# A change to a kernel

A Trainium2 kernel in Tile for eight cores. Each change is traced through the code before it is run; then its result is given, and at the end why.

## The inputs

From the reference program:

~~~python
kernel_name = 'mk_hybrid_d1_jaxref_r8_21788d'
~~~

The reference program's inputs, by name, type and shape, before any split over the cores:

~~~text
L0_attn_a_x: bfloat16 [2, 1024, 256]
L0_attn_a_wq: bfloat16 [256, 256]
L0_attn_a_wk: bfloat16 [256, 64]
L0_attn_a_wv: bfloat16 [256, 64]
L0_attn_a_wo: bfloat16 [256, 256]
L0_attn_b_Wq: bfloat16 [256, 256]
L0_attn_b_bq: bfloat16 [256]
L0_attn_b_Wk: bfloat16 [256, 256]
L0_attn_b_bk: bfloat16 [256]
L0_attn_b_Wv: bfloat16 [256, 256]
L0_attn_b_bv: bfloat16 [256]
L0_attn_b_Wo: bfloat16 [256, 256]
L0_attn_b_bo: bfloat16 [256]
L0_ffn_w_gate_up: bfloat16 [2048, 256]
L0_ffn_w_down: bfloat16 [256, 1024]
~~~

## The kernel

This version passes the check below. Parts that the changes do not touch are left out, as marked.

~~~python
# ... lines 1 to 4 stand in the diff
import concourse.tile as tile
from concourse import mybir
BF = mybir.dt.bfloat16
F32 = mybir.dt.float32
F16 = mybir.dt.float16
ACTF = mybir.ActivationFunctionType
ALU = mybir.AluOpType
AX = mybir.AxisListType
# ... lines 13 to 23 stand in the diff
    return out, off
def _f16(a):
    return np.ascontiguousarray(a).astype(np.float16)
def _tables():
    freq = 10000.0 ** (-(np.arange(4) * (2.0 / 8)))
    row = np.arange(128) % 32
    d, quad = row // 4, row % 4
    sign = np.where(d % 2 == 0, -1.0, 1.0)
# ... lines 32 to 36 left out
    mask = np.zeros((4, 128, 288))
    kap = np.arange(128)
    tau = np.arange(128) % 32
    kb = 4 * (kap % 32) + kap // 32
    for i in range(4):
        percore[i] = tab(4.0 * np.arange(256) + i, quad >= 2)
        mask[i, :, 0:128] = np.where(kap[None] <= 4 * tau[:, None] + i, 0, NEG)
        mask[i, :, 128:256] = np.where(kb[None] <= 4 * tau[:, None] + i, 0, NEG)
        mask[i, :, 256:288] = tau[:, None] == np.arange(32)[None]
# ... lines 46 to 48 left out
    return _f16(tk), _f16(percore), mask.astype(ml_dtypes.bfloat16), qtok.astype(np.float32), _f16(ktok)
class Side:
    def __init__(self, gen):
        self.gen, self.over = gen, False
    def step(self):
        if not self.over:
            self.over = next(self.gen, self) is self
    def drain(self):
        while not self.over:
            self.step()
# ... lines 59 to 62 left out
class _Kernel:
    def __init__(self, tc, ins, outs):
        self.tc, self.nc, self.ins, self.out = tc, tc.nc, ins, outs[0]
    def run(self):
        tc, nc = self.tc, self.nc
        with (
            tc.sbuf_pool(name="const", bufs=1) as cp,
            tc.sbuf_pool(name="work", bufs=2) as wp,
            tc.psum_pool(name="ps", bufs=1) as pp,
            tc.tile_pool(name="dram", bufs=1, space=bass.MemoryType.DRAM) as dp,
            nc.allow_non_contiguous_dma(reason="small bias loads"),
        ):
            self.cp, self.wp, self.pp, self.dp = cp, wp, pp, dp
            self.loads()
            self.acc = pp.tile([128, 2, 256], F32, name="acc", tag="acc", bufs=1)
            nc.vector.memset(self.acc[:], 0.0)
            self.nacc = 0
            self.pend = []
            self.done = 0
            with tc.manual_schedule(engines={mybir.EngineType.PE, mybir.EngineType.DVE, mybir.EngineType.Activation, mybir.EngineType.Pool}):
                self.body()
    def drive(self, main, side):
# ... lines 85 to 97 stand in the diff
        self.tail_b()
    def take(self, name):
        return lambda: getattr(self, name)
    def loads(self):
        nc, cp, ins = self.nc, self.cp, self.ins
        tk_np, pc_np, mk_np, qt_np, kt_np = _tables()
        mk_d = nc.inline_tensor(mk_np, "masks")
        qt_d = nc.inline_tensor(qt_np, "qtok")
# ... lines 106 to 114 left out
        self.x_all = cp.tile([128, 8, 256], BF, name="x_all")
        xv = x[0].rearrange("(j p) d -> p j d", p=128)
        self.w3 = cp.tile([128, 2, 384], BF, name="w3")
        self.xT = cp.tile([128, 2, 1024], BF, name="xT")
        self.tk = cp.tile([128, 1024], F16, name="tk")
        self.pc = cp.tile([128, 256], F16, name="pc")
        self.mk = cp.tile([128, 288], BF, name="mk")
        self.ident = cp.tile([128, 128], F16, name="ident")
# ... lines 123 to 127 left out
        self.identb = cp.tile([128, 128], BF, name="identb")
# ... lines 129 to 143 left out
        self.half = cp.tile([128, 8], F32, name="half")
        nc.vector.memset(self.half[:], -0.5)
        self.vauga = cp.tile([128, 8, 8, 32], BF, name="vauga")
        nc.vector.memset(self.vauga[:, :, :, 8:32], 1.0)
        warm = self.pp.tile([128, 128], F32, name="warm", tag="s", bufs=3)
        for _ in range(60):
# ... lines 150 to 152 left out
        self.one = cp.tile([128, 1], BF, name="one")
# ... lines 154 to 160 left out
        self.on = [cp.tile([128, 16, 32], F16, name=f"on{k}") for k in range(2)]
        self.bqk = cp.tile([128, 2, 4], BF, name="bqk")
        self.bvc = cp.tile([128, 4], BF, name="bvc")
        self.wox = cp.tile([128, 8, 256], BF, name="wox")
        for t in (self.wox, *self.on, self.bqk, self.bvc):
            nc.gpsimd.memset(t[:], 0.0)
        self.KTb = [cp.tile([128, 2, 512], F16, name=f"KTb{a}") for a in range(2)]
        self.hB = [cp.tile([128, 2, 512], F16, name=f"hB{a}") for a in range(2)]
        self.OTb = cp.tile([128, 4, 256], F16, name="OTb")
        self.vaugb = cp.tile([128, 8, 16, 32], BF, name="vaugb")
# ... lines 171 to 175 left out
        self.wgu = cp.tile([128, 2, 2048], BF, name="wgu")
        nc.sync.dma_start_transpose(out=self.wgu[:], in_=ins["L0_ffn_w_gate_up"][:])
        self.wd = cp.tile([128, 8, 256], BF, name="wd")
        nc.sync.dma_start_transpose(out=self.wd[:], in_=ins["L0_ffn_w_down"][:])
        self.wkb, self.wvb = (cp.tile([128, 2, 256], BF, name=n) for n in ("wkb", "wvb"))
        nc.sync.dma_start_transpose(out=self.wkb[:], in_=ins["L0_attn_b_Wk"][:])
        nc.sync.dma_start_transpose(out=self.wvb[:], in_=ins["L0_attn_b_Wv"][:])
        self.wqb = cp.tile([128, 2, 512], BF, name="wqb")
# ... lines 184 to 200 left out
        self.wob = cp.tile([128, 4, 256], BF, name="wob")
# ... lines 202 to 216 left out
        nc.sync.dma_start(out=self.qtok[:], in_=qt_d[bass.ds(i, 1)].rearrange("o p a -> (o p) a"))
        self.ktok = cp.tile([128, 2, 1024], F16, name="ktok_sb")
        for st in range(2):
            nc.sync.dma_start(out=self.ktok[:, st], in_=kt_d[st].partition_broadcast(128))
        self.bo = cp.tile([128, 256], BF, name="bo")
        nc.sync.dma_start(out=self.bo[:], in_=ins["L0_attn_b_bo"][:].partition_broadcast(128))
    def ybank(self, shape, name):
        return self.pp.tile(shape, F32, name=name, tag="y", bufs=1)
    def slot(self, shape, dt=F32, name="s"):
        return self.pp.tile(shape, dt, name=name, tag="s", bufs=3)
    def heat(self, n):
        ps = self.slot([128, 512], F32, "heat")
        for _ in range(n):
            self.nc.tensor.matmul(ps[:], self.zero[:, 0:128], self.zero[:, 0:512], start=True, stop=True)
    def ln(self, src, tag, act=False):
        nc, wp = self.nc, self.wp
        st = wp.tile([128, 6], F32, name="st" + tag, bufs=1)
        mv = wp.tile([128, 2], F32, name="mv" + tag, bufs=1)
        rs = wp.tile([128, 2], F32, name="rs" + tag, bufs=1)
        h = wp.tile([128, 256], F16, name="h" + tag, bufs=1)
        nc.vector.bn_stats(st[:], src)
        nc.vector.bn_aggr(mv[:], st[:])
        nc.gpsimd.tensor_scalar(rs[:, 0:1], mv[:, 1:2], 1e-5, None, ALU.add)
        nc.gpsimd.tensor_tensor(rs[:, 0:1], rs[:, 0:1], self.half[:, 0:1], ALU.pow)
        if act:
            nc.gpsimd.tensor_scalar(rs[:, 1:2], mv[:, 0:1], rs[:, 0:1], -1.0, ALU.mult, ALU.mult)
        yield
        if act:
            nc.scalar.activation(h[:], src, ACTF.Identity, bias=rs[:, 1:2], scale=rs[:, 0:1])
        else:
            nc.vector.tensor_scalar(h[:], src, mv[:, 0:1], rs[:, 0:1], ALU.subtract, ALU.mult)
        return h
    def turn(self, dst, h):
        nc = self.nc
        ps = self.slot([128, 2, 128], F16, "tp")
# ... lines 252 to 268 stand in the diff
                nc = self.nc
                nc.tensor.matmul(
                    self.acc[32 * g : 32 * g + 32, k % 2, 160:256],
                    self.zero[:, 0:32],
                    self.zero[:, 0:96],
                    start=False,
                    stop=False,
                    skip_group_check=True,
                )
    def flush(self):
        while self.pend:
            self.pv(*self.pend.pop(0))
    def scores(self, part, t, b, kt, qt, mask, scale):
        nc, wp = self.nc, self.wp
        lo, hi = PARTS[part]
        pcs, W = pieces(part, b)
        ps = [self.slot([128, 2, 512]) for _ in range(2)]
        for j, off, q0, w in pcs:
            diag = 32 * j >= lo
            for g in range(4) if diag else ():
                nc.tensor.matmul(
                    ps[g // 2][:, g % 2, off : off + 32],
                    mask[32 * g : 32 * g + 32],
                    self.mk[32 * g : 32 * g + 32, 256:288],
                    start=True,
                    stop=False,
                    skip_group_check=True,
                )
            for g in range(4):
                nc.tensor.matmul(
                    ps[g // 2][:, g % 2, off : off + w],
                    kt(g, t, j),
                    qt[32 * g : 32 * g + 32, t, q0:],
                    start=not diag,
                    stop=True,
                    skip_group_check=True,
# ... lines 305 to 312 stand in the diff
        nc, wp = self.nc, self.wp
        lo, hi = PARTS[part]
        nq = hi - lo
        acc = self.acc[:, half]
        jl = hi // 32 - 1
        pcs, W = pieces(part, b)
        for j, off, q0, w in pcs:
            for g in range(4):
                nc.tensor.matmul(
# ... lines 322 to 328 stand in the diff
        self.warm(1)
        if last and t % 2:
            self.normalize(part, t, hd, ot)
    def normalize(self, part, t, hd, ot):
        nc, wp = self.nc, self.wp
        lo, hi = PARTS[part]
        nq = hi - lo
        nb = nq // 32
        tr = wp.tile([128, 2 * nb, 32], F32, name="tr", tag=f"tr{part}")
        for k in range(2):
            nc.vector.transpose(
                tr[:, nb * k : nb * k + nb].rearrange("p a b -> p (a b)"), self.acc[:, k, 0:nq]
            )
        rl = tr[:, :, hd + 1 : hd + 2]
        nc.vector.reciprocal(rl, tr[:, :, hd : hd + 1])
        on = self.on[t // 2 % 2]
        nc.vector.tensor_tensor(
            on[:, 0 : 2 * nb, 0:hd], tr[:, :, 0:hd], rl.to_broadcast([128, 2 * nb, hd]), ALU.mult
        )
        for k in range(2):
            nc.vector.transpose(
                ot[:, t - 1 + k, lo:hi], on[:, nb * k : nb * k + nb].rearrange("p a b -> p (a b)")
            )
        acc = self.racc[:, hd // 16].rearrange("p (b two) -> p b two", two=2)
        nc.gpsimd.tensor_tensor(acc, acc, tr[:, :, hd : hd + 2], ALU.add)
        self.done += 2
    def check(self):
        nc, wp = self.nc, self.wp
# ... lines 357 to 366 stand in the diff
        nc.tensor.matmul(
            self.yo[:].rearrange("p a n -> p (a n)"), self.zero[:, 0:128], self.zero[:, 0:512],
            start=True, stop=False, skip_group_check=True,
        )
        with tc.For_i(0, 2, 1) as a:
            mask = wp.tile([128, 1024], F32, name="smask", bufs=1)
            nc.vector.tensor_scalar(mask[:], self.ktok[:, stage], self.qtok[:, bass.ds(a, 1)], NEG, ALU.is_gt, ALU.mult)
            with tc.For_i(0, 2, 1) as L, tc.For_i(0, T // 2, 1) as s:
                t = L * (T // 2) + s
                o4 = wp.tile([128, 128], F16, name="so4", bufs=1)
                with tc.For_i(0, 4, 1) as g:
                    q = wp.tile([128, 128], F16, name="sq", bufs=1)
                    nc.vector.tensor_scalar(
                        q[:],
                        Q[:, bass.ds(t, 1), bass.ds(a * 128, 128)].rearrange("p o q -> p (o q)"),
                        self.gm[:, bass.ds(g, 1)],
                        None,
                        ALU.mult,
                    )
                    ps = self.slot([128, 1024], F32, "ss")
                    for h in range(2):
                        nc.tensor.matmul(ps[:, 512 * h : 512 * h + 512], q[:], K(L, h), start=True, stop=True)
                    sm = wp.tile([128, 1024], F32, name="sm", bufs=1)
                    nc.vector.tensor_tensor(sm[:], ps[:], mask[:], ALU.add)
                    mx = wp.tile([128, 1], F32, name="mx", bufs=1)
                    nc.vector.reduce_max(mx[:], sm[:], axis=AX.X)
                    nc.vector.tensor_scalar(mx[:], mx[:], -scale, None, ALU.mult)
                    p = wp.tile([128, 1024], BF, name="sp", bufs=1)
                    nc.scalar.activation(p[:], sm[:], ACTF.Exp, scale=scale, bias=mx[:])
                    tp = self.slot([128, 8, 128], BF, "stp")
                    for j in range(8):
                        nc.tensor.transpose(tp[:, j], p[:, 128 * j : 128 * j + 128], self.identb[:])
                    pT = wp.tile([128, 8, 128], BF, name="spT", bufs=1)
                    nc.vector.tensor_copy(pT[:], tp[:])
                    po = self.slot([128, 32], F32, "spo")
                    for j in range(8):
                        nc.tensor.matmul(
                            po[:],
                            pT[:, j],
                            vaug[:, j, bass.ds(kv_of(L, s, g), 1)].rearrange("p o d -> p (o d)"),
# ... lines 407 to 409 left out
                    r = wp.tile([128, 1], F32, name="sr", bufs=1)
                    nc.vector.reciprocal(r[:], po[:, hd : hd + 1])
                    nc.vector.tensor_scalar(o4[:, bass.ds(32 * g, 32)], po[:], r[:], None, ALU.mult)
                to = self.slot([128, 128], F16, "sto")
                nc.tensor.transpose(to[:], o4[:], self.ident[:])
                ot = wp.tile([128, 128], F16, name="sot", bufs=1)
                nc.vector.tensor_copy(ot[:], to[:])
                nc.tensor.matmul(
                    self.yo[:, bass.ds(a, 1)].rearrange("p o n -> p (o n)"),
                    ot[:],
                    w[:, bass.ds(t, 1)].rearrange("p o n -> p (o n)"),
                    start=False,
# ... lines 422 to 449 stand in the diff
            self.nc.tensor.matmul(
                self.yo[:, a],
                ot[:, t, 128 * a : 128 * a + 128],
                w[:, t],
                start=(t == 0),
# ... lines 455 to 494 stand in the diff
            ps = gu[a, st] = self.slot([128, 2, 512], F32, "gu")
            for k in range(2):
                for m in range(4):
                    o = 1024 * k + 128 * (4 * st + m)
                    for c in range(2):
                        nc.tensor.matmul(
                            ps[:, k, 128 * m : 128 * m + 128],
                            self.wgu[:, c, o : o + 128],
                            hT[:, a, c],
                            start=(c == 0),
                            stop=(c == 1),
# ... lines 506 to 568 stand in the diff
        cm = self.slot([128, 384])
        for c in range(2):
            nc.tensor.matmul(cm[:], self.ones[:], self.w3[:, c], start=(c == 0), stop=(c == 1))
        wck = cp.tile([128, 2, 128], F16, name="wck")
        wcq = cp.tile([128, 2, 256], F16, name="wcq")
        def stats(a, b):
            mv = wp.tile([128, b - a, 2], F32, name="mvx", tag=f"mvx{a}", bufs=1)
            st = wp.tile([128, b - a, 6], F32, name="stx", tag=f"stx{a}", bufs=1)
            for j in range(a, b + 1):
                if j < b:
                    nc.vector.bn_stats(st[:, j - a], self.x_all[:, j])
                if j > a:
                    nc.vector.bn_aggr(mv[:, j - a - 1], st[:, j - a - 1])
            return mv
        rs = self.rs
        tkr = cp.tile([128, 1024], F16, name="tkr")
        pcr = cp.tile([128, 256], F16, name="pcr")
        xTo = cp.tile([128, 2, 256], BF, name="xTo")
        def halves(a, b):
            rh = wp.tile([128, 2, b - a], BF, name="rh", tag=f"rh{a}", bufs=1)
# ... lines 589 to 591 left out
        def spread(a, b, rh):
            bc = self.slot([128, 8, 128]) if a == 0 else self.ybank([128, 4, 128], "bc")
            for j in range(b - a):
                for h in range(2):
                    nc.tensor.matmul(
                        bc[:, j],
                        rh[:, h, j : j + 1].to_broadcast([128, 128]),
# ... lines 599 to 603 left out
        def tables(a, b, bcf):
            nc.vector.tensor_tensor(tkr[:, 128 * a : 128 * b], self.tk[:, 128 * a : 128 * b], bcf, ALU.mult)
# ... lines 606 to 643 left out
        KT = self.KTa = cp.tile([128, 2, 1024], F16, name="KTa")
        QT = self.QTa = cp.tile([128, 8, 256], F16, name="QTa")
        self.OTa = cp.tile([128, 8, 256], F16, name="OTa")
        def key(L, a, b, ps, c):
            nc.tensor.matmul(
                ps, wkx[:, c, L].rearrange("p g d q -> p (g d q)"), self.xT[:, c, a:b], start=(c == 0), stop=(c == 1)
            )
        def keyout(L, a, b, ps):
            nc.vector.tensor_tensor(KT[:, L, a:b], ps, tkr[:, a:b], ALU.mult)
# ... lines 653 to 672 left out
        def values(a, b):
            vps = self.ybank([128, 8, 64], "vps")
            for j in range(a, b):
                for c in range(2):
                    nc.tensor.matmul(
                        vps[:, j - a],
                        self.xT[:, c, 128 * j : 128 * j + 128],
                        wck[:, c, 64:128],
                        start=(c == 0),
                        stop=(c == 1),
                    )
            return vps
# ... lines 685 to 691 left out
        t = self.x_own = cp.tile([128, 2, 256], BF, name="x_own")
        xo = x.rearrange("o (t r) d -> (o r) t d", r=4)
# ... lines 694 to 698 left out
        def y(n):
            ps = self.ybank([128, 512], "pps")
            return ps, ps[:, 0:n]
        def y(n):
            ps = self.ybank([128, 512], "pps")
            return ps, ps[:, 0:n]
# ... lines 705 to 708 left out
        def q_piece(t0, part):
            _, ps = y(512)
# ... lines 711 to 713 left out
        ps = self.slot([128, 128], F32, "qps")[:]
# ... lines 715 to 719 left out
        ps = vps.rearrange("p j f -> p (j f)")[:, 256:384]
# ... lines 721 to 724 left out
        ps = y(256)[1]
# ... lines 726 to 730 left out
        nc.gpsimd.tensor_scalar(rs[:, SPLIT:], mv[:, :, 1], 1e-5, None, ALU.add)
        nc.gpsimd.tensor_tensor(rs[:, SPLIT:], rs[:, SPLIT:], self.half[:, SPLIT:], ALU.pow)
        nc.gpsimd.memset(self.vaugb[:, :, :, 16:32], 1.0)
        yield
        q_piece(4, 0)
        yield
        k_piece(1, 0, y(512)[1])
        rh = halves(SPLIT, 8)
        yield
        bcf = spread(SPLIT, 8, rh)
        tables(SPLIT, 8, bcf)
        yield
        q_piece(0, 1)
        yield
        k_piece(0, 1, y(512)[1])
        yield
        valuesout(SPLIT, 8, values(SPLIT, 8))
        yield
        k_piece(1, 1, y(512)[1])
        yield
        q_piece(4, 1)
        yield
    def owned(self, ap):
        return ap.rearrange("p (t r) -> p t r", r=4)[:, :, bass.ds(self.i, 1)].rearrange("p t o -> p (t o)")
    def attention_a(self, part):
        KT, QT = self.KTa, self.QTa
        qts = [QT[:, :, 128 * p : 128 * p + 128] for p in range(2)]
        kt = lambda g, t, j: KT[32 * g : 32 * g + 32, t // 4, 128 * j : 128 * j + 128]
        kv_of = lambda g, t: 4 * (t // 4) + g
        self.attn = (
            8, 8,
            lambda L, h: KT[:, bass.ds(L, 1), 512 * h : 512 * h + 512].rearrange("p o k -> p (o k)"),
# ... lines 763 to 873 stand in the diff
            nc.tensor.matmul(
                ps[:], self.bvc[:, t : t + 1].to_broadcast([128, 128]), self.wob[:, t], start=(t == 0), stop=(t == 3)
            )
        bvo = wp.tile([128, 256], F32, name="bvo", bufs=1)
        nc.vector.tensor_tensor(bvo[:], ps[:], self.bo[:], ALU.add)
        self.x2b = cp.tile([128, 2, 256], F32, name="x2b")
        nc.gpsimd.tensor_tensor(
            self.x2b[:], self.x2[:], bvo[:].unsqueeze(1).to_broadcast([128, 2, 256]), ALU.add
        )
    def bcast(self, every, mine, stream):
        n = mine.shape[0]
        with self.tc.collective(
            replica_groups=[list(range(8))], shared_outs=[every[:]], sems=1, stream=stream
        ) as cc:
            (recv,) = cc.sems
            cc.remote_dma_broadcast_einops(every[:], mine, remote_sem=recv, repeat="R p f -> S p R f")
            cc.wait_inc(recv, 16, acquire=[every[:]])
    def attention_b(self, part):
        KT = self.KTb
        kt = lambda g, t, j: KT[j // 4][32 * g : 32 * g + 32, t // 2, 128 * (j % 4) : 128 * (j % 4) + 128]
        kv_of = lambda g, t: 8 * (t // 2) + 2 * g + t % 2
        QT = self.QTb
        self.attn = (
            16, 4,
            lambda L, h: KT[h][:, bass.ds(L, 1)].rearrange("p o k -> p (o k)"),
# ... lines 899 to 919 stand in the diff
~~~

## The check

Each version is built for the chip and then run in the instruction-level simulator with its race detector on. The run must end, and the outputs must be finite and agree with the reference within bounds. A version can fail by a data race, a semaphore race, a deadlock, NaN or inf, wrong values, a read of memory that it has not written, or a refusal by the build. The simulator fills memory that was never written with NaN and refuses most reads of bytes that still belong to an earlier tile. Tile gives a tile its slot at its first write; tiles of one tag take their slots in the order in which the code first writes them, while other ready work may be reordered; a deadlock over slots is found when the kernel is built.

## Change 1, to the kernel above

~~~diff
--- before.py
+++ after.py
@@ -1,4 +1,5 @@
 from itertools import chain
+from types import SimpleNamespace
 import ml_dtypes
 import numpy as np
 import concourse.bass as bass
@@ -13,11 +14,12 @@
 NEG = -1.0e30
 PARTS = ((0, 128), (128, 256))
 SPLIT = 4
-BANKS = (((0, 1, 2, 3),), ((0, 1, 2, 7), (3, 4, 5, 6)))
-def pieces(part, bank):
+BANKS_A = (((0, 1, 2, 3),), ((0, 1, 2, 7), (3, 4, 5, 6)))
+BANKS_B = (((0, 1, 2, 3),), ((0, 1, 2, 3), (4, 5, 6, 7)))
+def pieces(part, blocks):
     lo, hi = PARTS[part]
     out, off = [], 0
-    for j in BANKS[part][bank]:
+    for j in blocks:
         q0 = max(lo, 32 * j)
         out.append((j, off, q0 - lo, hi - q0))
         off += hi - q0
@@ -85,13 +87,22 @@
         for _ in main:
             side.step()
     def body(self):
-        side = Side(chain(self.project_a(), self.early(8, self.take("OTa"), self.wox, self.take("x_own"), "a")))
+        x2 = self.x2 = self.cp.tile([128, 2, 256], F32, name="x2")
+        self.hT3 = [self.cp.tile([128, 2, 128], F16, name=f"hT3{a}") for a in range(2)]
+        early = self.early(8, self.take("OTa"), self.wox, self.take("x_own"), "a", x2, self.first_a)
+        side = Side(chain(self.project_a(), early))
         side.step()
         self.drive(self.attention_a(0), side)
         self.drive(self.attention_a(1), side)
         side.drain()
-        self.side = None
         self.tail_a()
+        self.done = 0
+        self.side = Side(
+            chain(
+                self.project_b(),
+                self.early(4, self.take("OTb"), self.wob, self.take("x2b"), "b", self.xo),
+            )
+        )
         self.drive(self.attention_b(0), self.side)
         self.drive(self.attention_b(1), self.side)
         self.side.drain()
@@ -252,17 +263,14 @@
         for c in range(2):
             nc.tensor.transpose(ps[:, c], h[:, 128 * c : 128 * c + 128], self.ident[:])
         nc.scalar.copy(dst, ps[:])
-    def attend(self, part, T, hd, kt, qt, vaug, kv_of, ot, mask, scale):
-        banks = BANKS[part]
-        for t in range(T):
-            half = self.nacc % 2
-            self.nacc += 1
-            for b in range(len(banks)):
-                p = self.scores(part, t, b, kt, qt, mask, scale)
-                self.pend.append((part, t, b, p, half, hd, vaug, kv_of, ot, b == len(banks) - 1))
-                yield
-                if len(self.pend) > 2:
-                    self.pv(*self.pend.pop(0))
+    def attend(self, part, order, banks, hd, kt, qt, vaug, kv_of, ot, mask, scale):
+        for t, b in order:
+            p = self.scores(part, t, banks[part][b], kt, qt, mask, scale)
+            last = b == len(banks[part]) - 1
+            self.pend.append((part, t, banks[part][b], p, t % 2, hd, vaug, kv_of, ot, last))
+            yield
+            if len(self.pend) > 2:
+                self.pv(*self.pend.pop(0))
     def warm(self, n):
         for k in range(n):
             for g in range(4):
@@ -305,8 +313,8 @@
                 )
         out = []
         for pair in range(2):
-            p = wp.tile([128, 2, W], BF, name="p", tag=f"p{W}", bufs=8)
-            nc.scalar.activation(p[:], ps[pair][:, :, 0:W], ACTF.Exp, scale=scale)
+            p = wp.tile([128, 2, 512], BF, name="p", bufs=8)[:, :, 0:W]
+            nc.scalar.activation(p, ps[pair][:, :, 0:W], ACTF.Exp, scale=scale)
             out.append(p)
         return out
     def pv(self, part, t, b, p, half, hd, vaug, kv_of, ot, last):
@@ -322,7 +330,7 @@
                     acc[32 * g : 32 * g + 32, q0:nq],
                     vaug[:, j, kv_of(g, t)],
                     p[g // 2][:, g % 2, off : off + w],
-                    start=(j == 0),
+                    start=(j == 0 and t % 2 == 0),
                     stop=(j == jl),
                     skip_group_check=True,
                 )
@@ -357,10 +365,14 @@
         hd = self.attn[0]
         bad = wp.tile([128, 16], BF, name="bad", bufs=1)
         nc.gpsimd.tensor_scalar(bad[:], self.racc[:, hd // 16], 1e30, None, ALU.is_gt)
-        ps = self.slot([1, 16], F32, "flag")
-        nc.tensor.matmul(ps[:], self.one[:], bad[:], start=True, stop=True)
-        return ps
-    def safe(self, x1, x0, hT, hm, tag):
+        ps = self.acc[0:1, 0, 128:144]
+        nc.tensor.matmul(ps, self.one[:], bad[:], start=True, stop=True, skip_group_check=True)
+        flag = wp.tile([1, 1], mybir.dt.int32, name="flag", bufs=1)
+        nc.vector.reduce_max(flag[:], ps, axis=AX.X)
+        return flag
+    def safe(self, more):
+        _, _, _, x0, tag = self.stage
+        x1, hT = self.x1, self.hT
         nc, wp, tc = self.nc, self.wp, self.tc
         hd, T, K, Q, vaug, kv_of, stage, scale = self.attn
         w = self.stage[2]
@@ -422,28 +434,11 @@
                     stop=False,
                     skip_group_check=True,
                 )
-            x, y, x_in = (v[:, bass.ds(a, 1)].rearrange("p o n -> p (o n)") for v in (x1, self.yo, x0))
-            nc.vector.tensor_tensor(x, y, x_in, ALU.add)
-            norm = self.ln(x, tag + "s")
-            next(norm)
-            self.turn(hT[:, bass.ds(a, 1)].rearrange("p o c q -> p (o c) q"), self.finish(norm))
-        with tc.For_i(0, 8, 1) as m:
-            ps = self.slot([128, 2, 512], F32, "sgu")
-            for k in range(2):
-                for c in range(2):
-                    nc.tensor.matmul(
-                        ps[:, k, 0:128],
-                        self.wgu[:, c, bass.ds(m * 128 + 1024 * k, 128)],
-                        hT[:, 0, c],
-                        start=(c == 0),
-                        stop=(c == 1),
-                    )
-            th, sg = (wp.tile([128, 128], F32, name=n, bufs=1) for n in ("sth", "ssg"))
-            nc.scalar.activation(th[:], ps[:, 0, 0:128], ACTF.Tanh, scale=0.5)
-            nc.vector.scalar_tensor_tensor(sg[:], th[:], 1.0, ps[:, 0, 0:128], ALU.add, ALU.mult)
-            nc.vector.tensor_tensor(
-                hm[:, bass.ds(m, 1)].rearrange("p o q -> p (o q)"), sg[:], ps[:, 1, 0:128], ALU.mult
-            )
+        nc.vector.tensor_tensor(x1[:, 0], self.yo[:, 0], x0[:, 0], ALU.add)
+        norm = self.ln(x1[:, 0], tag + "s")
+        next(norm)
+        self.turn(hT[:, 0], self.finish(norm))
+        more()
     def out_proj(self, a, ts):
         T, ot, w, _, _ = self.stage
         for t in ts:
@@ -455,40 +450,48 @@
                 stop=(t == T - 1),
                 skip_group_check=True,
             )
-    def early(self, T, ot, w, x0, tag):
+    def early(self, T, ot, w, x0, tag, dst, then=None):
         nc, cp = self.nc, self.cp
         while self.done < T:
             yield
-        yield
+        if not then:
+            yield
         ot, x0 = ot(), x0()
         self.stage = T, ot, w, x0, tag
         self.yo = self.ybank([128, 2, 256], "yo")
         x1 = self.x1 = cp.tile([128, 2, 256], F32, name="x1" + tag)
-        for t in range(0, T, 2):
-            self.out_proj(0, (t, t + 1))
+        hT = self.hT = cp.tile([128, 2, 2, 128], F16, name="hT" + tag)
+        n = 4 if then else 2
+        for t in range(0, T, n):
+            self.out_proj(0, range(t, t + n))
             yield
         nc.vector.tensor_tensor(x1[:, 0], self.yo[:, 0], x0[:, 0], ALU.add)
-        yield
+        if not then:
+            yield
         h = yield from self.ln(x1[:, 0], tag + "0")
         yield
-        hT = self.hT = cp.tile([128, 2, 2, 128], F16, name="hT" + tag)
         self.turn(hT[:, 0], h)
         yield
+        self.ffn(dst)
+        self.nout = 0
+        if then:
+            yield from then(self.f)
+            self.yo = self.ybank([128, 2, 256], "yo")
         for t in range(0, T - 2, 2):
             while self.done < min(T + t + 4, 2 * T - 2):
                 yield
             self.out_proj(1, (t, t + 1))
+            self.nout = t + 2
             yield
     def finish(self, g):
         try:
             next(g)
         except StopIteration as e:
             return e.value
-    def late(self, dst, then):
-        nc, wp, cp = self.nc, self.wp, self.cp
-        T, ot, w, x0, tag = self.stage
-        x1 = self.x1
-        hT = self.hT
+    def ffn(self, dst):
+        nc, wp = self.nc, self.wp
+        tag = self.stage[4]
+        x1, hT = self.x1, self.hT
         hm = [wp.tile([128, 8, 128], BF, name=f"hm{tag}{a}", bufs=1) for a in range(2)]
         gu, th = {}, {}
         def gate_up(a, st):
@@ -506,63 +509,85 @@
                         )
             t = th[a, st] = wp.tile([128, 512], F32, name="th", tag="th", bufs=3)
             nc.scalar.activation(t[:], ps[:, 0], ACTF.Tanh, scale=0.5)
+        def piece(ps, m):
+            for k in range(2):
+                for n in range(2):
+                    o = 1024 * k + 128 * (m + n)
+                    for c in range(2):
+                        nc.tensor.matmul(
+                            ps[:, k, 128 * n : 128 * n + 128],
+                            self.wgu[:, c, o : o + 128],
+                            hT[:, 0, c],
+                            start=(c == 0),
+                            stop=(c == 1),
+                        )
+            t = wp.tile([128, 256], F32, name="thp")
+            nc.scalar.activation(t[:], ps[:, 0], ACTF.Tanh, scale=0.5)
+            return t
+        def piece_out(ps, m, t):
+            sg = wp.tile([128, 256], F32, name="sgp")
+            nc.vector.scalar_tensor_tensor(sg[:], t[:], 1.0, ps[:, 0], ALU.add, ALU.mult)
+            nc.vector.tensor_tensor(
+                hm[0][:, m : m + 2].rearrange("p m q -> p (m q)"), sg[:], ps[:, 1], ALU.mult
+            )
         def stt(a, st, dt=F32):
             sg = wp.tile([128, 512], dt, name="sg", tag=f"sg{dt}", bufs=3)
             nc.vector.scalar_tensor_tensor(sg[:], th[a, st][:], 1.0, gu[a, st][:, 0], ALU.add, ALU.mult)
             return sg
+        def copy_up(a, st):
+            up = wp.tile([128, 512], BF, name="up", bufs=1)
+            nc.scalar.copy(up[:], gu[a, st][:, 1])
+            return up
         def mult(a, st, sg, up=None):
             o = hm[a][:, 4 * st : 4 * st + 4].rearrange("p m q -> p (m q)")
             if up is None:
                 nc.vector.tensor_tensor(o, sg[:], gu[a, st][:, 1], ALU.mult)
             else:
                 nc.gpsimd.tensor_tensor(o, sg[:], up[:], ALU.mult)
-        def down(a, st):
+        def down(a, st, y):
             for m in range(4 * st, 4 * st + 4):
                 nc.tensor.matmul(
-                    y[:, a], hm[a][:, m], self.wd[:, m], start=(m == 0), stop=(m == 7), skip_group_check=True
-                )
-        def residual(a):
-            return nc.vector.scalar_tensor_tensor(dst[:, a], y[:, a], 0.5, x1[:, a], ALU.mult, ALU.add)
-        self.pv(*self.pend.pop(0))
-        self.pv(*self.pend.pop(0))
-        gate_up(0, 0)
-        gate_up(0, 1)
-        self.out_proj(1, (T - 2, T - 1))
-        sg = stt(0, 0)
-        bad = self.check()
-        nc.vector.tensor_tensor(x1[:, 1], self.yo[:, 1], x0[:, 1], ALU.add)
-        g = self.ln(x1[:, 1], tag + "1")
-        next(g)
-        flag = wp.tile([1, 1], mybir.dt.int32, name="flag", bufs=1)
-        nc.vector.reduce_max(flag[:], bad[:], axis=AX.X)
-        mult(0, 0, sg)
-        h = self.finish(g)
-        self.heat(8)
-        self.turn(hT[:, 1], h)
-        mult(0, 1, stt(0, 1))
+                    y, hm[a][:, m], self.wd[:, m], start=(m == 0), stop=(m == 7), skip_group_check=True
+                )
+        def residual(a, y):
+            return nc.vector.scalar_tensor_tensor(dst[:, a], y, 0.5, x1[:, a], ALU.mult, ALU.add)
+        self.f = SimpleNamespace(
+            hm=hm, gate_up=gate_up, piece=piece, piece_out=piece_out, stt=stt, copy_up=copy_up, mult=mult, down=down, residual=residual
+        )
+    def hidden(self, hm):
+        nc, wp, tc = self.nc, self.wp, self.tc
+        with tc.For_i(0, 8, 1) as m:
+            ps = self.slot([128, 2, 512], F32, "sgu")
+            for k in range(2):
+                for c in range(2):
+                    nc.tensor.matmul(
+                        ps[:, k, 0:128],
+                        self.wgu[:, c, bass.ds(m * 128 + 1024 * k, 128)],
+                        self.hT[:, 0, c],
+                        start=(c == 0),
+                        stop=(c == 1),
+                    )
+            th, sg = (wp.tile([128, 128], F32, name=n, bufs=1) for n in ("sth", "ssg"))
+            nc.scalar.activation(th[:], ps[:, 0, 0:128], ACTF.Tanh, scale=0.5)
+            nc.vector.scalar_tensor_tensor(sg[:], th[:], 1.0, ps[:, 0, 0:128], ALU.add, ALU.mult)
+            nc.vector.tensor_tensor(
+                hm[:, bass.ds(m, 1)].rearrange("p o q -> p (o q)"), sg[:], ps[:, 1, 0:128], ALU.mult
+            )
+    def guard(self, more):
+        nc = self.nc
+        self.flush()
+        flag = self.check()
+        self.out_proj(1, range(self.nout, self.stage[0]))
         unsafe = nc.values_load(
             flag[:], min_val=0, max_val=128, skip_runtime_bounds_check_because="it is a sum of 128 zeros and ones"
         )
         with self.tc.If(unsafe > 0):
-            self.safe(x1, x0, hT, hm[0], tag)
-        y = self.ybank([128, 2, 256], "y")
-        down(0, 0)
-        gate_up(1, 0)
-        up = wp.tile([128, 512], BF, name="up", bufs=1)
-        nc.scalar.copy(up[:], gu[1, 0][:, 1])
-        down(0, 1)
-        gate_up(1, 1)
-        mult(1, 0, stt(1, 0, BF), up)
-        residual(0)
-        g = then(0)
-        next(g)
-        down(1, 0)
-        mult(1, 1, stt(1, 1))
-        next(g)
-        down(1, 1)
-        self.last = residual(1)
-        for _ in chain(g, then(1)):
-            pass
+            self.safe(more)
+    def second(self):
+        nc = self.nc
+        _, _, _, x0, tag = self.stage
+        nc.vector.tensor_tensor(self.x1[:, 1], self.yo[:, 1], x0[:, 1], ALU.add)
+        return self.ln(self.x1[:, 1], tag + "1")
     def project_a(self):
         nc, cp, wp = self.nc, self.cp, self.wp
         x = self.ins["L0_attn_a_x"]
@@ -763,111 +788,135 @@
             QT,
             self.vauga, lambda L, s, g: L * 4 + g, 0, 8 ** -0.5,
         )
-        return self.attend(part, 8, 8, kt, qts[part], self.vauga, kv_of, self.OTa, self.mk[:, 0:128], 8 ** -0.5)
+        order = [(t, b) for t in range(8) for b in range(1 + part)]
+        return self.attend(part, order, BANKS_A, 8, kt, qts[part], self.vauga, kv_of, self.OTa, self.mk[:, 0:128], 8 ** -0.5)
+    def first_a(self, f):
+        ps = None
+        for m in range(0, 8, 2):
+            if ps is not None:
+                f.piece_out(ps, m - 2, t)
+            ps = self.ybank([128, 2, 256], "gup")
+            t = f.piece(ps, m)
+            yield
+        f.piece_out(ps, 6, t)
+        y = self.ybank([128, 256], "y0")[:]
+        f.down(0, 0, y)
+        yield
+        f.down(0, 1, y)
+        f.residual(0, y)
+        h = yield from self.ln(self.x2[:, 0], "x0")
+        yield
+        self.turn(self.hT3[0][:], h)
+        yield
+    def queries(self, a):
+        ps = self.slot([128, 4, 128], F32, "qb")
+        for t in range(4):
+            for k in range(2):
+                self.nc.tensor.matmul(
+                    ps[:, t],
+                    self.wqb[:, k, 128 * t : 128 * t + 128],
+                    self.hT3[a][:, k],
+                    start=(k == 0),
+                    stop=(k == 1),
+                )
+        return ps
+    def queries_out(self, a, ps):
+        self.nc.vector.tensor_tensor(
+            self.QTb[:, :, 128 * a : 128 * a + 128],
+            ps[:],
+            self.bqk[:, 0].unsqueeze(2).to_broadcast([128, 4, 128]),
+            ALU.add,
+        )
+    def send(self, a):
+        self.bcast(self.hG[a], self.hT3[a][:].rearrange("p c f -> p (c f)"), f"h{a}")
     def tail_a(self):
-        nc, cp, wp = self.nc, self.cp, self.wp
-        x2 = self.x2 = cp.tile([128, 2, 256], F32, name="x2")
-        hT3 = [cp.tile([128, 2, 128], F16, name=f"hT3{a}") for a in range(2)]
+        cp, f = self.cp, self.f
         self.hG = [cp.tile([128, 8, 256], F16, name=f"hG{a}") for a in range(2)]
         self.QTb = cp.tile([128, 4, 256], F16, name="QTb")
-        def queries(a):
-            ps = self.slot([128, 4, 128], F32, "qb")
-            for t in range(4):
-                for k in range(2):
-                    nc.tensor.matmul(
-                        ps[:, t],
-                        self.wqb[:, k, 128 * t : 128 * t + 128],
-                        hT3[a][:, k],
-                        start=(k == 0),
-                        stop=(k == 1),
-                    )
-            return ps
-        def queries_out(a, ps):
-            nc.vector.tensor_tensor(
-                self.QTb[:, :, 128 * a : 128 * a + 128], ps[:], self.bqk[:, 0].unsqueeze(2).to_broadcast([128, 4, 128]), ALU.add
-            )
-        def send(a, h):
-            self.turn(hT3[a][:], h)
-            self.bcast(self.hG[a], hT3[a][:].rearrange("p c f -> p (c f)"), f"h{a}")
-        def then(a):
-            g = self.ln(x2[:, a], f"x{a}", act=(a == 0))
-            next(g)
-            if a == 0:
-                yield
-                send(a, self.finish(g))
-                yield
-                self.qps = queries(a)
-                return
-            queries_out(0, self.qps)
-            h = self.finish(g)
-            self.heat(9)
-            self.start_b()
-            send(a, h)
-            self.more_queries = lambda: queries_out(a, queries(a))
-            self.start_b()
-        self.late(x2, then)
-    def start_b(self):
-        if self.side is None:
-            self.done = 0
-            self.side = Side(chain(self.project_b(), self.early(4, self.take("OTb"), self.wob, self.take("x2b"), "b")))
-        self.side.step()
+        self.xo = cp.tile([128, 2, 256], BF, name="xo")
+        def more():
+            self.hidden(f.hm[0])
+            y = self.yo[:, 0]
+            f.down(0, 0, y)
+            f.down(0, 1, y)
+            f.residual(0, y)
+            norm = self.ln(self.x2[:, 0], "xs")
+            next(norm)
+            self.turn(self.hT3[0][:], self.finish(norm))
+        self.guard(more)
+        self.send(0)
+        g = self.second()
+        next(g)
+        self.queries_out(0, self.queries(0))
+        h = self.finish(g)
+        self.turn(self.hT[:, 1], h)
+        self.gather(0)
+        f.gate_up(1, 0)
+        self.key(0, 0, self.slot([128, 512], F32, "kb")[:])
+        f.gate_up(1, 1)
+        f.mult(1, 0, f.stt(1, 0))
+    def gather(self, a):
+        src = self.hG[a][:, bass.ds(self.b * 4, 4)].rearrange("p r (c j f) -> p r c j f", c=2, f=32)
+        for c in range(2):
+            self.nc.vector.tensor_copy(
+                self.hB[a][:, c].rearrange("p (j r f) -> p j r f", r=4, f=32),
+                src[:, :, c].rearrange("p r j f -> p j r f"),
+            )
+    def key(self, c, a, ps):
+        nc = self.nc
+        for k in range(2):
+            nc.tensor.matmul(
+                ps, self.wkb[:, k, 128 * c : 128 * c + 128], self.hB[a][:, k], start=(k == 0), stop=(k == 1)
+            )
+        o, bias = self.KTb[a][:, c], self.bqk[:, 1, c : c + 1]
+        if c + a == 0:
+            nc.scalar.activation(o, ps, ACTF.Identity, bias=bias)
+        else:
+            nc.vector.tensor_scalar(o, ps, bias, None, ALU.add)
     def project_b(self):
-        nc, cp, wp = self.nc, self.cp, self.wp
-        KT, hB = self.KTb, self.hB
-        def gather(a):
-            src = self.hG[a][:, bass.ds(self.b * 4, 4)].rearrange("p r (c j f) -> p r c j f", c=2, f=32)
-            for c in range(2):
-                nc.vector.tensor_copy(
-                    hB[a][:, c].rearrange("p (j r f) -> p j r f", r=4, f=32), src[:, :, c].rearrange("p r j f -> p j r f")
-                )
-        def key(c, a, ps):
-            for k in range(2):
-                nc.tensor.matmul(
-                    ps, self.wkb[:, k, 128 * c : 128 * c + 128], hB[a][:, k], start=(k == 0), stop=(k == 1)
-                )
-        def keyout(c, a, ps):
-            o, bias = KT[a][:, c], self.bqk[:, 1, c : c + 1]
-            if c + a == 0:
-                nc.scalar.activation(o, ps, ACTF.Identity, bias=bias)
-            else:
-                nc.vector.tensor_scalar(o, ps, bias, None, ALU.add)
-        def values(j0, ps):
-            for j in range(2):
+        nc, cp, wp, f = self.nc, self.cp, self.wp, self.f
+        hB = self.hB
+        def values(j0, ps, n=2):
+            for j in range(n):
                 b = 128 * (j0 % 4 + j)
                 for c in range(2):
                     nc.tensor.matmul(
                         ps[:, j], hB[j0 // 4][:, c, b : b + 128], self.wvb[:, c], start=(c == 0), stop=(c == 1)
                     )
-            nc.vector.tensor_copy(
-                self.vaugb[:, j0 : j0 + 2, :, 0:16], ps[:].rearrange("p k (h d) -> p k h d", d=16)
-            )
+            for j in range(0, n, 2):
+                nc.vector.tensor_copy(
+                    self.vaugb[:, j0 + j : j0 + j + 2, :, 0:16],
+                    ps[:, j : j + 2].rearrange("p k (h d) -> p k h d", d=16),
+                )
         def y():
             return self.ybank([128, 2, 256], "yb")
-        gather(0)
-        yield
-        for c in range(2):
-            ps = self.ybank([128, 512], "kb") if c else self.slot([128, 512], F32, "kb")
-            key(c, 0, ps[:])
-            keyout(c, 0, ps[:])
-        yield
-        values(0, y())
-        yield
-        values(2, y())
-        yield
-        gather(1)
-        self.more_queries()
-        yield
+        f.mult(1, 1, f.stt(1, 1))
+        y1 = self.ybank([128, 256], "y1")[:]
+        f.down(1, 0, y1)
+        self.key(1, 0, self.slot([128, 512], F32, "kb")[:])
+        yield
+        f.down(1, 1, y1)
+        f.residual(1, y1)
+        g = self.ln(self.x2[:, 1], "x1")
+        next(g)
+        values(0, self.slot([128, 4, 256], F32, "vb"), 4)
+        yield
+        self.turn(self.hT3[1][:], self.finish(g))
+        self.send(1)
+        yield
+        self.queries_out(1, self.queries(1))
+        yield
+        yield
+        self.gather(1)
         ps = self.ybank([128, 512], "kb")
-        key(0, 1, ps[:])
-        keyout(0, 1, ps[:])
+        self.key(0, 1, ps[:])
         yield
         values(4, y())
         yield
         values(6, y())
         yield
         ps = self.ybank([128, 512], "kb")
-        key(1, 1, ps[:])
-        keyout(1, 1, ps[:])
+        self.key(1, 1, ps[:])
         yield
         ps = self.ybank([128, 256], "bvo")
         for t in range(4):
@@ -899,21 +948,43 @@
             QT,
             self.vaugb, lambda L, s, g: L * 8 + g * 2 + s, 1, 0.25,
         )
+        order = [(t + k, b) for t in (0, 2) for b in range(1 + part) for k in range(2)]
         return self.attend(
-            part, 4, 16, kt, QT[:, :, 128 * part : 128 * part + 128], self.vaugb, kv_of, self.OTb, self.mk[:, 128:256], 0.25
+            part, order, BANKS_B, 16, kt, QT[:, :, 128 * part : 128 * part + 128], self.vaugb, kv_of, self.OTb,
+            self.mk[:, 128:256], 0.25,
         )
     def tail_b(self):
-        nc, cp = self.nc, self.cp
-        xo = cp.tile([128, 2, 256], BF, name="xo")
+        nc, cp, f, xo = self.nc, self.cp, self.f, self.xo
         ov = self.out.rearrange("b (a p i) d -> b a p i d", a=2, i=4)
-        def then(a):
-            G = cp.tile([128, 8, 256], BF, name=f"G{a}")
-            if a == 0:
-                yield
-            self.bcast(G, xo[:, a], f"o{a}")
-            if a == 0:
-                yield
-            Gv = G[:].rearrange("p (b i) d -> p b i d", b=2)
+        G = [cp.tile([128, 8, 256], BF, name=f"G{a}") for a in range(2)]
+        def out(a):
+            Gv = G[a][:].rearrange("p (b i) d -> p b i d", b=2)
             for b in range(2):
                 (nc.sync, nc.scalar)[b * a].dma_start(out=ov[b, a], in_=Gv[:, b])
-        self.late(xo, then)
+        self.guard(lambda: None)
+        g = self.second()
+        next(g)
+        f.gate_up(0, 0)
+        f.gate_up(0, 1)
+        sg = f.stt(0, 0)
+        h = self.finish(g)
+        self.turn(self.hT[:, 1], h)
+        f.mult(0, 0, sg)
+        f.mult(0, 1, f.stt(0, 1))
+        y = self.ybank([128, 2, 256], "y")
+        f.down(0, 0, y[:, 0])
+        f.gate_up(1, 0)
+        sg = f.stt(1, 0, BF)
+        up = f.copy_up(1, 0)
+        f.down(0, 1, y[:, 0])
+        f.gate_up(1, 1)
+        f.mult(1, 0, sg, up)
+        f.residual(0, y[:, 0])
+        self.bcast(G[0], xo[:, 0], "o0")
+        f.down(1, 0, y[:, 1])
+        f.mult(1, 1, f.stt(1, 1))
+        out(0)
+        f.down(1, 1, y[:, 1])
+        f.residual(1, y[:, 1])
+        self.bcast(G[1], xo[:, 1], "o1")
+        out(1)
~~~

### Trace

1. Hunks in order.
 - Import of `SimpleNamespace`; `BANKS` split into `BANKS_A` and `BANKS_B`; `pieces` takes a block list.
 - `body`: creates `x2` and `hT3`, gives `early` a `then`, and builds the B side before `attention_b`.
 - `attend`: explicit order, half = `t % 2`. `p` becomes one tag of 512 columns with 8 buffers.
 - `pv`: `start=(j == 0 and t % 2 == 0)`.
 - `check`: writes `acc[0:1, 0, 128:144]` instead of a slot.
 - `safe`: recomputes only half 0, then calls `more`.
 - `ffn`, `guard`, `second`: `late` cut into parts; `hidden`: the `sgu` loop taken out of `safe`; `early` now calls `ffn`; tags `s` (3) and `y` (1), new `thp` and `sgp`.
 - `first_a`, `tail_a`, `project_b`, `tail_b`: reordered work on `hT3`, `hG`, `KTb`, `vaugb`, `QTb`, `xo`, `G`.

2. Does the odd half still begin clean with no start flag? `acc` is [128, 2, 256] F32 = 2048 B, one bank. The Trainium skill's PSUM page says a first matmul clears the bits over the whole bank on the quadrants written, and that a later group's first matmul then overwrites. For t=0, j=0 each g starts in its own quadrant, which clears columns 256..383 too. For t=1, j=0 the bits are clear, so it overwrites 0:128 of half 1. Other matmul writers are `warm(1)`, with k=0 only and columns 160:256 of half 0, and the check at 128:144 of half 0. Neither sets a bit in half 1's columns 0:128.

3. Do B's interleaved blocks hold? Part 1 order: (0,0),(1,0),(0,1),(1,1),(2,0),(3,0),(2,1),(3,1). The start comes at (0,0). Block 1 has j=4..7 and no start, so it adds onto bits set by block 0, which covered all 128 columns of each half. Normalization runs at (1,1), after (0,1). The next start, (2,0), writes the same tile that the transposes read, so Tile orders it. The old flag would have broken this order; the new one matches it.

4. Do the score widths fit? Part 1 of B: block 0 gives 4×128 = 512, block 1 gives 128+96+64+32 = 320. Part 1 of A: 416 and 416. Part 0: 320. All are at most 512, one bank per g. In block 1 the mask matmul at `off:off+32` clears the bank, and the scores then add on 32 columns and overwrite the rest. Earlier pieces are complete by then. `p` takes 8×2048 B, less than the two old tags (8×1280 + 8×1664).

5. How many `p` tiles are live? Two pending entries plus a new one give 6, under 8.

6. Can `done` stall a drain? After A part 1, entries (7,0),(7,1) remain, so done = 8+6 = 14 = 2T−2. After B part 1, (2,1),(3,1) remain, so done = 4+2 = 6 = 2T−2. `early` therefore ends in both. `nout` is 6 for A and 2 for B; `guard` flushes and then projects 6,7 and 2,3. The reset `self.done = 0` follows `tail_a`, whose guard flushed.

7. Is the single `y` slot ever needed twice? A: the first `yo` ends at the add into `x1[:, 0]`. Each `gup` is read by `piece_out` before the next `ybank` is written. `y0` runs to `residual(0, y)`. The second `yo` is used by `out_proj(1)` and by `guard`, and its last read is in `second`. `y1` is written at `project_b` step 1 and last read at step 2; between them `key(1, 0)` and `values(0)` use slots. Then `kb`, `yb`, `yb`, `kb` and `bvo` come in turn, each finished within its step on the printed lines. B's `yo` ends in `second`, before `y`. No overlap exists in code order.

8. Tag `s`, three slots. In `tail_a`, gu(1,0) is live while the key slot comes and goes, then gu(1,1) makes two, and `mult(1, 0)` frees the first. gu(1,1) stays live into `attention_b(0)`: the first `scores` takes two, making exactly three, and both are read by Exp in that call. Step 1 then reads gu(1,1) through `stt` and `mult` before asking for the key slot. In `tail_b` two gu tiles plus the transpose slot make three. `mult(0, 0)` and `mult(0, 1)` then free both before `gate_up(1, 0)`. `vb` is [128, 4, 256] F32 = 4096 B, the same as the score slot. No cycle.

9. Is anything in B read before it is written?
 - Scores (0,0) need `KTb[0][:, 0]` and the first half of `QTb`: both written in `tail_a`.
 - Scores (2,0) need `KTb[0][:, 1]`, written in step 1.
 - The first `pv` comes after step 3 and needs `vaugb` 0..3, written in step 2.
 - Part 1 scores (0,0) follow step 4, which calls `queries_out(1, ...)`.
 - Step 5 is empty; step 6 does `gather(1)` and `key(0, 1)`.
 - Scores (0,1), which need `KTb[1][:, 0]`, follow step 6.
 - Steps 7 and 8 write `vaugb` 4..7, and `pv` (0,1) comes after step 9.
 - Step 9 writes `KTb[1][:, 1]`; scores (2,1) follow step 10.

 Every read has its writer ahead.

10. Do the rebound names point to the right tiles? `project_b` binds `f` on its first step, before B's `early` calls `ffn`. A's closures keep A's `x1`, `hT` and `hm`. `self.xo` and `QTb` are made in `tail_a`, before `body` evaluates `self.xo`. `x2b` needs both halves of `x2`; half 1 comes from step 2's `residual(1, y1)`.

11. Does the fallback clobber A's second `yo`? `safe` first zeroes all 512 columns, then accumulates both a. `more` runs `down(0, 0, y)` into `yo[:, 0]`; its start clears bits of `yo[:, 1]`, but that group is finished and the data stay. `second` reads `yo[:, 1]` afterwards. `x2[:, 0]` and `hT3[0]` are rewritten before `send(0)`. In B, `more` does nothing and `gate_up(0, …)` comes after the guard, so it sees the new `hT`.

12. Is `check` in `acc` safe? `flush` has run all `pv` and normalizations. The matmul has M=1 and 16 columns in one bank, and `reduce_max` on VectorE reads it. The next user is B's first `pv`, in the same tile and so ordered.

13. Are the new operands legal? `piece_out`, `residual` and `queries_out` each have one PSUM input on VectorE. GpSimd touches only SBUF (`sg`, `up`, `mv`, `rs`). `piece` writes 4×128 columns, one bank, each group closed before the next start.

14. Tag reuse: `ln` with "x0" shares names with the `stats` tags `stx0` and `mvx0`. `first_a` runs after `project_a` has ended in the chain, so the older tiles see no later access.

15. The broadcasts h0, h1, o0, o1 keep their order and separate streams on every core. `hG` and `G` are const tiles with no other writer. `residual(1)` writes `xo[:, 1]`, apart from the `xo[:, 0]` being sent.

16. Weighing: no fault was found. The riskiest access is the odd half's unflagged first matmul in `acc`, closed by the even `t` start that clears the whole bank. Second is the three-slot count at `attention_b`'s first scores, closed by `f.mult(1, 1, f.stt(1, 1))` in step 1. The internals of the collective are not printed. The forecast is a pass.

Verdict before the run: it passes the check (chance of passing: 83 in 100).

### Result

The version passed the check.

## Why change 1 passed

A near version deadlocked:

~~~text
concourse.bass_interp.DeadlockException: Deadlock detected!
Tile ss_3029 (needed by I-2974, BassTileConditionalBlock from kernel.py::560) is waiting for a slot of tag 's' of pool 'ps' (bufs=3); only 2 of that tag's slots are held (by gu_2922, gu_2941), but this control-flow block can't start until as many are free as its body uses.
If the tiles on a line above must be live at the same time, raise bufs= for their tag or give some of them another tag.
Core 0, ins I-3103, InstTensorTensor from kernel.py::565 deadlocked waiting for instruction I-3066, InstMatmult from kernel.py::429 to complete in instruction I-3103
[cut]
~~~

From that version to this one (the hunks that bear on the fault; 10 others are left out):

~~~diff
--- before.py
+++ after.py
@@ -539,18 +545,36 @@
             else:
                 nc.gpsimd.tensor_tensor(o, sg[:], up[:], ALU.mult)
-        def down(a, st):
+        def down(a, st, y):
             for m in range(4 * st, 4 * st + 4):
                 nc.tensor.matmul(
-                    y[:, a], hm[a][:, m], self.wd[:, m], start=(m == 0), stop=(m == 7), skip_group_check=True
-                )
-        def residual(a):
-            return nc.vector.scalar_tensor_tensor(dst[:, a], y[:, a], 0.5, x1[:, a], ALU.mult, ALU.add)
+                    y, hm[a][:, m], self.wd[:, m], start=(m == 0), stop=(m == 7), skip_group_check=True
+                )
+        def residual(a, y):
+            return nc.vector.scalar_tensor_tensor(dst[:, a], y, 0.5, x1[:, a], ALU.mult, ALU.add)
         self.f = SimpleNamespace(
-            hm=hm, gate_up=gate_up, stt=stt, copy_up=copy_up, mult=mult, down=down, residual=residual
-        )
-    def guard(self, more, beside):
+            hm=hm, gate_up=gate_up, piece=piece, piece_out=piece_out, stt=stt, copy_up=copy_up, mult=mult, down=down, residual=residual
+        )
+    def hidden(self, hm):
+        nc, wp, tc = self.nc, self.wp, self.tc
+        with tc.For_i(0, 8, 1) as m:
+            ps = self.slot([128, 2, 512], F32, "sgu")
+            for k in range(2):
+                for c in range(2):
+                    nc.tensor.matmul(
+                        ps[:, k, 0:128],
+                        self.wgu[:, c, bass.ds(m * 128 + 1024 * k, 128)],
+                        self.hT[:, 0, c],
+                        start=(c == 0),
+                        stop=(c == 1),
+                    )
+            th, sg = (wp.tile([128, 128], F32, name=n, bufs=1) for n in ("sth", "ssg"))
+            nc.scalar.activation(th[:], ps[:, 0, 0:128], ACTF.Tanh, scale=0.5)
+            nc.vector.scalar_tensor_tensor(sg[:], th[:], 1.0, ps[:, 0, 0:128], ALU.add, ALU.mult)
+            nc.vector.tensor_tensor(
+                hm[:, bass.ds(m, 1)].rearrange("p o q -> p (o q)"), sg[:], ps[:, 1, 0:128], ALU.mult
+            )
+    def guard(self, more):
         nc = self.nc
         self.flush()
-        beside()
         flag = self.check()
         self.out_proj(1, range(self.nout, self.stage[0]))
@@ -768,14 +792,17 @@
         return self.attend(part, order, BANKS_A, 8, kt, qts[part], self.vauga, kv_of, self.OTa, self.mk[:, 0:128], 8 ** -0.5)
     def first_a(self, f):
-        f.gate_up(0, 0)
-        yield
-        f.mult(0, 0, f.stt(0, 0))
-        f.gate_up(0, 1)
-        yield
-        f.mult(0, 1, f.stt(0, 1))
-        f.down(0, 0)
-        yield
-        f.down(0, 1)
-        f.residual(0)
+        ps = None
+        for m in range(0, 8, 2):
+            if ps is not None:
+                f.piece_out(ps, m - 2, t)
+            ps = self.ybank([128, 2, 256], "gup")
+            t = f.piece(ps, m)
+            yield
+        f.piece_out(ps, 6, t)
+        y = self.ybank([128, 256], "y0")[:]
+        f.down(0, 0, y)
+        yield
+        f.down(0, 1, y)
+        f.residual(0, y)
         h = yield from self.ln(self.x2[:, 0], "x0")
         yield
@@ -928,33 +958,33 @@
         ov = self.out.rearrange("b (a p i) d -> b a p i d", a=2, i=4)
         G = [cp.tile([128, 8, 256], BF, name=f"G{a}") for a in range(2)]
-        def beside():
-            f.gate_up(0, 0)
-            f.gate_up(0, 1)
         def out(a):
             Gv = G[a][:].rearrange("p (b i) d -> p b i d", b=2)
             for b in range(2):
                 (nc.sync, nc.scalar)[b * a].dma_start(out=ov[b, a], in_=Gv[:, b])
-        self.guard(lambda: None, beside)
+        self.guard(lambda: None)
         g = self.second()
         next(g)
-        f.mult(0, 0, f.stt(0, 0))
+        f.gate_up(0, 0)
+        f.gate_up(0, 1)
+        sg = f.stt(0, 0)
         h = self.finish(g)
-        self.heat(4)
         self.turn(self.hT[:, 1], h)
+        f.mult(0, 0, sg)
         f.mult(0, 1, f.stt(0, 1))
-        f.down(0, 0)
+        y = self.ybank([128, 2, 256], "y")
+        f.down(0, 0, y[:, 0])
         f.gate_up(1, 0)
         sg = f.stt(1, 0, BF)
         up = f.copy_up(1, 0)
-        f.down(0, 1)
+        f.down(0, 1, y[:, 0])
         f.gate_up(1, 1)
         f.mult(1, 0, sg, up)
-        f.residual(0)
+        f.residual(0, y[:, 0])
         self.bcast(G[0], xo[:, 0], "o0")
-        f.down(1, 0)
+        f.down(1, 0, y[:, 1])
         f.mult(1, 1, f.stt(1, 1))
         out(0)
-        f.down(1, 1)
-        f.residual(1)
+        f.down(1, 1, y[:, 1])
+        f.residual(1, y[:, 1])
         self.bcast(G[1], xo[:, 1], "o1")
         out(1)
~~~

The easiest place to break was the conditional in `guard`. The body of `safe` takes tiles of tag `s` (`ss`, `stp`, `spo`, `sto`, `tp`) from only three slots. The deciding rule comes from the message: such a block "can't start until as many are free as its body uses".

The near version called `beside()` before the `If`, and in `tail_b` that issued `f.gate_up(0, 0)` and `f.gate_up(0, 1)`. These are likely the `gu_2922` and `gu_2941` of the message. Their last readers, the `stt` and `mult` calls, came after the guard. One slot was free and the block needed more. The stalled I-3103 is likely the add in `second`: it waits for I-3066, a matmul likely inside the block, and the reads that would free both slots sit behind it on the manually ordered VectorE.

The passing version calls `self.guard(lambda: None)` first and both `gate_up` calls afterwards, so no such tile spans the block. Before the A guard, `first_a` works in `ybank` tiles, apart from the `s` slot of its `turn`, whose freeing copy is issued in that same call; `check` writes `self.acc[0:1, 0, 128:144]`. The scores' slots wait only for Exp reads issued earlier.

On a chip. No chip run of this version is shown, and a pass in the simulator leaves that open.

The trace in hindsight. The forecast was right, but the deciding risk was not tested. Step 8 counts slots in `tail_a`, `attention_b(0)` and `tail_b`, yet not what the `If` body needs, and step 16 ranks other places as riskiest. Steps 2, 3, 6 and 9 recount correctly: 14 and 6 for `done`, 6 and 2 for `nout`.

Step 7 is false in "between them `key(1, 0)` and `values(0)` use slots": `f.residual(1, y1)` comes before `values(0, ...)`, so of these two only the key slot lies between. The no-overlap finding stands. Step 1 is false in "recomputes only half 0": `safe` accumulates both halves of `self.yo`, as step 11 says, and rebuilds only `x1[:, 0]` and `hT[:, 0]`.

Step 14 leans partly on left-out lines of `project_a`, and step 15 on the unprinted collective. The pass settles both for the simulator only. Whether the check's inputs ever entered the fallback is not shown.

To carry over. When work moves across a conditional whose body takes tiles of a shared tag, count the slots still held at its entry, and check that their last readers are not issued behind it.
